# A change to a kernel

A Trainium2 kernel in raw Bass. Each change is traced through the code before it is run; then its result is given, and at the end why.

## The inputs

The reference program's inputs, by name, type and shape:

~~~text
x: float32 [12500, 64]
src: int32 [200000]
dst: int32 [200000]
edge_attr_2: float32 [200000, 2]
edge_type_8: int32 [200000]
L0_gnn_W1: float32 [9, 64, 64]
L0_gnn_root1: float32 [64, 64]
L0_gnn_b1: float32 [64]
L0_gnn_W2: float32 [9, 64, 64]
L0_gnn_root2: float32 [64, 64]
L0_gnn_b2: float32 [64]
L1_gnn_W1: float32 [8, 64, 64]
L1_gnn_root1: float32 [64, 64]
L1_gnn_b1: float32 [64]
L1_gnn_W2: float32 [8, 64, 64]
L1_gnn_root2: float32 [64, 64]
L1_gnn_b2: float32 [64]
~~~

## The kernel

This version passes the check below. Lines that stand in the diff are not repeated here, as marked.

~~~python
from contextlib import ExitStack
import concourse.bass as bass
from concourse import mybir
FP32 = mybir.dt.float32
INT32 = mybir.dt.int32
ALU = mybir.AluOpType
ACT = mybir.ActivationFunctionType
AX = mybir.AxisListType
NODES, EDGES, D = 12500, 200000, 64
P = 128
WINDOW = 128
ROWS = -(-NODES // P)
NODES_UP = ROWS * P
GROUP = 14
CHUNK = 2
CHUNKS = GROUP // CHUNK
GROUPS = -(-EDGES // (P * GROUP))
PAIRS = GROUPS // 2
TILES = GROUPS * GROUP
ACC_ROWS = NODES_UP + WINDOW
SPLINE_K, RELATIONS = 9, 8
LAYER_K = [SPLINE_K, SPLINE_K, RELATIONS, RELATIONS]
# ... lines 23 to 33 stand in the diff
    with ctx:
        def sb(name, shape, dt=FP32):
# ... lines 36 to 51 stand in the diff
        A_sb = sb("A_sb", [P, SPLINE_K * D])
# ... lines 53 to 66 stand in the diff
        bias_sb = [sb(f"bias{l}", [P, D]) for l in range(LAYERS)]
        ident = sb("ident", [P, P])
        node_i = sb("node_i", [P, WINDOW], INT32)
        node = sb("node", [P, WINDOW])
        eps = sb("eps", [P, 1])
        zeros = sb("zeros", [P, D])
        least = sb("least", [P, 2, GROUPS])
        ends = sb("ends", [GROUPS, 2])
        ends_wide = sb("ends_wide", [GROUPS, 2, P])
        ends_i = sb("ends_i", [1, 2, GROUPS], INT32)
        span = sb("span", [1, GROUPS])
        tab = sb("tab", [1, GROUPS, 2], INT32)
        mean = sb("mean", [P, ROWS])
        var = sb("var", [P, ROWS])
        std = sb("std", [P, ROWS])
# ... lines 82 to 89 stand in the diff
        s_const = sem("s_const")
# ... lines 91 to 103 stand in the diff
        s_init = sem("s_init")
        s_acc_init = sem("s_acc_init")
        s_tab_min = sem("s_tab_min")
        s_tab_T = sem("s_tab_T")
        s_tab_ends = sem("s_tab_ends")
        s_tab_wide = sem("s_tab_wide")
        s_tab = sem("s_tab")
# ... lines 111 to 118 stand in the diff
        s_AT_sb = sem("s_AT_sb")
        s_O = sem("s_O")
        s_sum = sem("s_sum")
        s_acc_load = sem("s_acc_load")
        s_acc_store = sem("s_acc_store")
        s_out = sem("s_out")
        block = ctx.enter_context(nc.Block())
        def node_view(dram, a, b):
            return dram[0:NODES_UP, :].rearrange("(p r) f -> p r f", r=ROWS)[:, a:b, :]
        def counter(eng, name):
            reg = eng.alloc_register(name)
            eng.reg_mov(reg, 0)
# ... lines 131 to 155 stand in the diff
                    start = eng.value_load(tab[0:1, bass.ds(g, 1), 0:1].rearrange("p a b -> p (a b)"),
                                           min_val=0, max_val=NODES)
                    count = eng.value_load(tab[0:1, bass.ds(g, 1), 1:2].rearrange("p a b -> p (a b)"),
                                           min_val=1, max_val=MAX_PASSES)
                    eng.reg_mov(first_row, start)
# ... lines 161 to 185 stand in the diff
            eng.wait_ge(s_pool, 1)
# ... lines 187 to 195 stand in the diff
                        eng.wait_ge(s_index, group + 1)
# ... lines 197 to 203 stand in the diff
        def _(eng):
            eng.wait_ge(s_root_zero, 1)
            for l in range(LAYERS):
                full, rest = divmod(LAYER_K[l] * D, P)
                eng.dma_start(root_sb[l][0:D, 0:D], roots[l]).then_inc(s_weights, 16)
                eng.dma_start(root_sb[l][D:P, D:2 * D], roots[l]).then_inc(s_weights, 16)
                eng.dma_start(bias_sb[l][:, :], biases[l].rearrange("(a f) -> a f", a=1).to_broadcast([P, D]))\
                   .then_inc(s_weights, 16)
                eng.dma_start(W_sb[l][:, 0:full, :],
                              weights[l][0:full * P, :].rearrange("(c p) f -> p c f", p=P)).then_inc(s_weights, 16)
# ... lines 214 to 280 stand in the diff
        @block.tensor
        def _(eng):
# ... lines 283 to 290 stand in the diff
                for t in range(n):
                    r = b * BATCH + 2 * t
                    last = eng.transpose(AT[:, b % 2, t * P:(t + 1) * P],
                                         h[:, r:r + 2, :].rearrange("p r f -> p (r f)"), ident[:, :])
                last.then_inc(s_hT, 1)
            def root_batch(l, b):
                eng.wait_ge(s_hT_sb, l * BATCHES + b + 1)
                if b >= 2:
                    eng.wait_ge(s_init, l * BATCHES + b - 1)
                n = min(BATCH, ROWS - b * BATCH) // 2
                for t in range(n):
                    last = eng.matmul(O[:, b % 2, t * 2 * D:(t + 1) * 2 * D], hT_sb[:, b % 2, t * P:(t + 1) * P],
                                      root_sb[l][:, :], start=True, stop=True)
                last.then_inc(s_root, 1)
            def group_tables():
                eng.wait_ge(s_tab_min, 1)
                for i in range(2):
                    last = eng.transpose(AT[0:GROUPS, 0, i * P:(i + 1) * P], least[:, i, :], ident[:, :])
                last.then_inc(s_tab_T, 1)
                eng.wait_ge(s_tab_ends, 1)
                for i in range(2):
                    last = eng.matmul(O[:, 0, i * P:i * P + GROUPS], ends_wide[:, i, :], ident[0:GROUPS, 0:GROUPS],
                                      start=True, stop=True)
# ... lines 314 to 321 stand in the diff
                    last = eng.transpose(AT[0:rest, 1, 0:P], A_sb[:, full * P:full * P + rest], ident[:, :])
# ... lines 323 to 330 stand in the diff
                if rest:
                    last = eng.matmul(O[:, 0, 0:D], AT_sb[0:rest, full, :], W_sb[l][0:rest, full, :],
                                      start=False, stop=True)
                last.then_inc(s_O, 1)
            passes = counter(eng, "tensor_passes")
            for l in range(LAYERS):
                if l == 0:
                    group_tables()
# ... lines 339 to 373 stand in the diff
        @block.vector
        def _(eng):
            steps = [0]
            def step(ins):
                steps[0] += 1
                ins.then_inc(s_v, 1)
            def settled():
                eng.wait_ge(s_v, steps[0])
            for l in range(LAYERS):
                step(eng.memset(root_sb[l][:, :], 0.0))
# ... lines 384 to 399 stand in the diff
                    step(eng.tensor_scalar(mean[:, a:b], mean[:, a:b], 1.0 / D, None, MUL))
# ... lines 401 to 418 stand in the diff
                settled()
                by_group = rel[:, :].rearrange("p (g t) -> p g t", t=GROUP)
                step(eng.tensor_reduce(least[:, 0, :], by_group, AX.X, ALU.min))
                eng.tensor_reduce(least[:, 1, :], by_group, AX.X, MAX).then_inc(s_tab_min, 1)
                eng.wait_ge(s_tab_T, 1)
                step(eng.tensor_reduce(ends[:, 0:1], AT[0:GROUPS, 0, 0:P], AX.X, ALU.min))
                step(eng.tensor_reduce(ends[:, 1:2], AT[0:GROUPS, 0, P:2 * P], AX.X, MAX))
                settled()
                eng.tensor_copy(ends_wide[:, :, :], ends[:, :].unsqueeze(2).to_broadcast([GROUPS, 2, P]))\
                   .then_inc(s_tab_ends, 1)
                eng.wait_ge(s_tab_wide, 1)
                step(eng.tensor_tensor(by_group, by_group,
                                       O[:, 0, 0:GROUPS].unsqueeze(2).to_broadcast([P, GROUPS, GROUP]), SUB))
                step(eng.tensor_copy(ends_i[0:1, :, :],
                                     O[0:1, 0, 0:2 * P].rearrange("p (a g) -> p a g", a=2)[:, :, 0:GROUPS]))
                settled()
                step(eng.tensor_tensor(ends_i[0:1, 1, :], ends_i[0:1, 1, :], ends_i[0:1, 0, :], SUB))
                step(eng.tensor_copy(tab[0:1, :, 0], ends_i[0:1, 0, :]))
                settled()
                step(eng.tensor_scalar(ends_i[0:1, 1, :], ends_i[0:1, 1, :], WINDOW.bit_length() - 1, None,
                                       ALU.arith_shift_right))
                settled()
# ... lines 441 to 497 stand in the diff
                    eng.tensor_tensor(acc_init[:, r0:r1, :],
# ... lines 499 to 508 stand in the diff
                        count = eng.value_load(tab[0:1, bass.ds(g, 1), 1:2].rearrange("p a b -> p (a b)"),
# ... lines 510 to 520 stand in the diff
                                eng.tensor_tensor(S[:, t0:t1, :],
                                                  node[:, :].unsqueeze(1).to_broadcast([P, CHUNK, WINDOW]),
# ... lines 523 to 545 stand in the diff
def kernel(**inputs):
    import numpy as np
    import concourse.bacc as bacc
    from concourse.bass_utils import run_bass_kernel_spmd
    def by_tile(a, fill):
        a = np.asarray(a)
        up = np.full((TILES * P,) + a.shape[1:], fill, a.dtype)
        up[:EDGES] = a
        up = up.reshape((GROUPS, P, GROUP) + a.shape[1:])
        return np.ascontiguousarray(np.moveaxis(up, 1, 0)).reshape((P, TILES) + a.shape[1:])
    x = np.zeros((NODES_UP, D), np.asarray(inputs["x"]).dtype)
    x[:NODES] = inputs["x"]
    arrays = {
        "x": x,
        "src": by_tile(inputs["src"], 0),
        "dst": by_tile(inputs["dst"], NODES),
        "attr": np.ascontiguousarray(np.moveaxis(by_tile(inputs["edge_attr_2"], 0), 2, 1)),
        "etype": by_tile(inputs["edge_type_8"], 0),
    }
    for part in ("L0", "L1"):
        for n in ("1", "2"):
            w = np.asarray(inputs[f"{part}_gnn_W{n}"])
            arrays[f"W_{part}_{n}"] = np.ascontiguousarray(w.reshape(-1, D))
            arrays[f"root_{part}_{n}"] = np.ascontiguousarray(inputs[f"{part}_gnn_root{n}"])
            arrays[f"b_{part}_{n}"] = np.ascontiguousarray(inputs[f"{part}_gnn_b{n}"])
    nc = bacc.Bacc("TRN2", target_bir_lowering=False, num_devices=1)
    aps = {name: nc.dram_tensor(name, a.shape, mybir.dt.from_np(a.dtype), kind="ExternalInput").ap()
           for name, a in arrays.items()}
    out = nc.dram_tensor("out", (NODES_UP, D), FP32, kind="ExternalOutput").ap()
    layers = [f"{part}_{n}" for part in ("L0", "L1") for n in ("1", "2")]
    gnn_kernel(nc, aps["x"], aps["src"], aps["dst"], aps["attr"], aps["etype"],
               [aps["W_" + s] for s in layers], [aps["root_" + s] for s in layers],
               [aps["b_" + s] for s in layers], out)
    got = run_bass_kernel_spmd(nc, [arrays], core_ids=[0])
    return got.results[0]["out"][:NODES]
~~~

## The check

Each version is built for the chip and then run in the instruction-level simulator with its race detector on. The run must end, and the outputs must be finite and agree with the reference within bounds. A version can fail by a data race, a semaphore race, a deadlock, NaN or inf, wrong values, a read of memory that it has not written, or a refusal by the build. The simulator fills memory that was never written with NaN and refuses most reads of bytes that still belong to an earlier tile.

## Change 1, to the kernel above

~~~diff
--- before.py
+++ after.py
@@ -23,11 +23,14 @@
 LAYERS = len(LAYER_K)
 LAST_N = 1 << 17
 MAX_PASSES = -(-(NODES + 1) // WINDOW)
-HALVES = [(0, 48), (48, ROWS)]
+PARTS = [(0, 24), (24, 48), (48, 72), (72, ROWS)]
+LONGEST = max(b - a for a, b in PARTS)
 BATCH = 8
 BATCHES = -(-ROWS // BATCH)
 EPS = 1e-5
 MUL, ADD, SUB, MAX = ALU.mult, ALU.add, ALU.subtract, ALU.max
+BANK = 512
+SPLITS = {SPLINE_K: 2, RELATIONS: 1}
 assert GROUPS % 2 == 0 and GROUP % CHUNK == 0
 def gnn_kernel(nc, x, src, dst, attr, etype, weights, roots, biases, out):
     ctx = ExitStack()
@@ -36,16 +39,17 @@
             return ctx.enter_context(nc.sbuf_tensor(name, shape, dt))
         def sem(name):
             return ctx.enter_context(nc.semaphore(name))
-        table = [nc.dram_tensor(f"table{l}", (NODES_UP, D), FP32, kind="Internal").ap() for l in range(LAYERS)]
+        table = {l: nc.dram_tensor(f"table{l}", (NODES_UP, D), FP32, kind="Internal").ap() for l in (0, 2)}
         acc = [nc.dram_tensor(f"acc{l}", (ACC_ROWS, D), FP32, kind="Internal").ap() for l in range(LAYERS)]
         xres = sb("xres", [P, ROWS, D])
         h = sb("h", [P, ROWS, D])
-        coef = sb("coef", [P, TILES, SPLINE_K])
+        basis = sb("basis", [P, 2, TILES, 3])
         rel = sb("rel", [P, TILES])
         srcs = sb("srcs", [P, TILES + 2 * GROUP], INT32)
-        etypes = sb("etypes", [P, TILES], INT32)
+        relation = sb("relation", [P, TILES])
         rows = sb("rows", [P, 2, GROUP, D])
         index = sb("index", [P, 2, GROUP], INT32)
+        coef = sb("coef", [P, GROUP, SPLINE_K])
         relq = sb("relq", [P, GROUP])
         S = sb("S", [P, GROUP, WINDOW])
         M = sb("M", [P, GROUP, SPLINE_K * D])
@@ -53,14 +57,12 @@
         AT_sb = sb("AT_sb", [P, 5, P])
         acc_in = sb("acc_in", [P, D])
         acc_sum = sb("acc_sum", [P, D])
+        acc_init = sb("acc_init", [P, ROWS, D])
         flat = M[:, :, :].rearrange("p t n -> p (t n)")
         attr_sb = flat[:, 0:2 * TILES].rearrange("p (a t) -> p a t", a=2)
-        dst_sb = flat[:, 2 * TILES:3 * TILES].bitcast(INT32)
-        squares = flat[:, 3 * TILES:3 * TILES + (ROWS - 48) * D]
-        S_flat = S[:, :, :].rearrange("p t n -> p (t n)")
-        basis = [[attr_sb[:, 0, :], flat[:, 2 * TILES:3 * TILES], flat[:, 3 * TILES:4 * TILES]],
-                 [attr_sb[:, 1, :], S_flat[:, 0:TILES], flat[:, 4 * TILES:5 * TILES]]]
-        acc_init = flat[:, 0:ROWS * D].rearrange("p (r f) -> p r f", f=D)
+        etype_sb = flat[:, 2 * TILES:3 * TILES].bitcast(INT32)
+        squares = [flat[:, 3 * TILES + i * LONGEST * D:3 * TILES + (i + 1) * LONGEST * D] for i in range(2)]
+        dst_sb = acc_init[:, :, :].rearrange("p r f -> p (r f)")[:, 0:TILES].bitcast(INT32)
         hT_sb = sb("hT_sb", [P, 2, 4 * P])
         W_sb = [sb(f"W{l}", [P, 5, D]) for l in range(LAYERS)]
         root_sb = [sb(f"root{l}", [P, 2 * D]) for l in range(LAYERS)]
@@ -82,8 +84,8 @@
         A = ctx.enter_context(nc.psum_tensor("A", [P, 2, 1024], FP32))
         AT = ctx.enter_context(nc.psum_tensor("AT", [P, 2, 512], FP32))
         O = ctx.enter_context(nc.psum_tensor("O", [P, 2, 512], FP32))
-        s_x = [sem(f"s_x{i}") for i in range(2)]
-        s_acc_back = [sem(f"s_acc_back{i}") for i in range(2)]
+        s_x = [sem(f"s_x{i}") for i in range(len(PARTS))]
+        s_acc_back = [sem(f"s_acc_back{i}") for i in range(len(PARTS))]
         s_edges = [sem(f"s_edges_{n}") for n in ("src", "dst", "attr", "type")]
         s_weights = sem("s_weights")
         s_root_zero = sem("s_root_zero")
@@ -91,13 +93,14 @@
         s_pool = sem("s_pool")
         s_node = sem("s_node")
         s_v = sem("s_v")
+        s_basis = sem("s_basis")
         s_centred = sem("s_centred")
         s_squares = sem("s_squares")
-        s_squares_used = sem("s_squares_used")
         s_var = sem("s_var")
         s_std = sem("s_std")
         s_h = sem("s_h")
         s_table = sem("s_table")
+        s_finished = sem("s_finished")
         s_hT = sem("s_hT")
         s_hT_sb = sem("s_hT_sb")
         s_root = sem("s_root")
@@ -111,8 +114,8 @@
         s_index = sem("s_index")
         s_gathered = [[sem(f"s_gathered{a}_{c}") for c in range(CHUNKS)] for a in range(2)]
         s_rel = sem("s_rel")
+        s_coef = sem("s_coef")
         s_vec_chunk = sem("s_vec_chunk")
-        s_act_chunk = sem("s_act_chunk")
         s_chunk_free = sem("s_chunk_free")
         s_A_sb = sem("s_A_sb")
         s_AT = sem("s_AT")
@@ -131,25 +134,28 @@
             return reg
         @block.sync
         def _(eng):
-            for i, (a, b) in enumerate(HALVES):
+            eng.dma_start(dst_sb, dst).then_inc(s_edges[1], 16)
+            for i, (a, b) in enumerate(PARTS):
                 eng.dma_start(xres[:, a:b, :], node_view(x, a, b)).then_inc(s_x[i], 16)
+                if i == 0:
+                    eng.dma_start(attr_sb, attr).then_inc(s_edges[2], 16)
+            eng.dma_start(etype_sb, etype).then_inc(s_edges[3], 16)
             eng.dma_start(srcs[:, 0:TILES], src).then_inc(s_edges[0], 16)
             eng.dma_start(srcs[:, TILES:], src[:, 0:2 * GROUP]).then_inc(s_edges[0], 16)
-            eng.dma_start(dst_sb, dst).then_inc(s_edges[1], 16)
-            eng.dma_start(attr_sb, attr).then_inc(s_edges[2], 16)
-            eng.dma_start(etypes[:, :], etype).then_inc(s_edges[3], 16)
+            eng.dma_start(acc_in[:, :], x[0:P, :]).then_inc(s_acc_load, 16)
             passes = counter(eng, "sync_passes")
             first_row = counter(eng, "sync_first_row")
             stores = counter(eng, "sync_stores")
             sums = counter(eng, "sync_sums")
             for l in range(LAYERS):
-                for i, (a, b) in enumerate(HALVES):
-                    eng.wait_ge(s_h, 2 * l + i + 1)
-                    eng.dma_start(node_view(table[l], a, b), h[:, a:b, :]).then_inc(s_table, 16)
+                if l in table:
+                    for i, (a, b) in enumerate(PARTS):
+                        eng.wait_ge(s_h, len(PARTS) * (l // 2) + i + 1)
+                        eng.dma_start(node_view(table[l], a, b), h[:, a:b, :]).then_inc(s_table, 16)
                 eng.wait_ge(s_init, BATCHES * (l + 1))
-                eng.dma_start(node_view(acc[l], 0, ROWS), acc_init).then_inc(s_acc_init, 16)
-                eng.dma_start(acc[l][NODES_UP:ACC_ROWS, :], zeros[:, :]).then_inc(s_acc_init, 16)
-                eng.wait_ge(s_acc_init, 32 * (l + 1))
+                eng.dma_start(node_view(acc[l], 0, ROWS), acc_init[:, :, :]).then_inc(s_acc_init, 16)
+                eng.dma_start(acc[l][NODES_UP:ACC_ROWS, :], zeros[:, :]).then_inc(s_acc_store, 16)
+                eng.wait_ge(s_acc_init, 16 * (l + 1))
                 if l == 0:
                     eng.wait_ge(s_tab, 1)
                 with eng.Fori(0, GROUPS) as g:
@@ -161,25 +167,27 @@
                     with eng.Fori(0, count):
                         n = eng.snap(passes, min_val=0, max_val=LAST_N)
                         window = acc[l][bass.ds(eng.snap(first_row, min_val=0, max_val=NODES), WINDOW), :]
-                        eng.reg_mov(stores, n * 16)
-                        eng.reg_mov(sums, n + (l + 1))
+                        eng.reg_mov(stores, n * 16 + 16 * (l + 1))
+                        eng.reg_mov(sums, n + (l + 2))
                         eng.wait_ge(s_acc_store, stores)
                         eng.wait_ge(s_sum, sums)
                         eng.dma_start(acc_in[:, :], window).then_inc(s_acc_load, 16)
-                        eng.wait_ge(s_sum, n + (l + 2))
+                        eng.wait_ge(s_sum, n + (l + 3))
                         eng.dma_start(window, acc_sum[:, :]).then_inc(s_acc_store, 16)
                         eng.reg_add(passes, passes, 1)
                         eng.reg_add(first_row, first_row, WINDOW)
-                stored = eng.snap(eng.snap(passes, min_val=0, max_val=LAST_N) * 16)
-                eng.wait_ge(s_acc_store, stored)
-                eng.wait_ge(s_table, 32 * (l + 1))
+                n = eng.snap(passes, min_val=0, max_val=LAST_N)
+                eng.reg_mov(stores, n * 16 + 16 * (l + 1))
+                eng.wait_ge(s_acc_store, stores)
+                eng.sem_inc(s_finished, 1)
+                eng.wait_ge(s_table, 16 * len(PARTS) * (l // 2 + 1))
                 eng.wait_ge(s_root, BATCHES * (l + 1))
-                for i, (a, b) in enumerate(HALVES):
+                for i, (a, b) in enumerate(PARTS):
                     eng.dma_start(h[:, a:b, :], node_view(acc[l], a, b)).then_inc(s_acc_back[i], 16)
-            for i, (a, b) in enumerate(HALVES):
-                eng.wait_ge(s_h, 2 * LAYERS + i + 1)
+            for i, (a, b) in enumerate(PARTS):
+                eng.wait_ge(s_h, 2 * len(PARTS) + i + 1)
                 eng.dma_start(node_view(out, a, b), h[:, a:b, :]).then_inc(s_out, 16)
-            eng.wait_ge(s_out, 32)
+            eng.wait_ge(s_out, 16 * len(PARTS))
         @block.gpsimd
         def _(eng):
             eng.memset(ident[:, :], 0.0).then_inc(s_pool, 1)
@@ -187,9 +195,28 @@
             eng.affine_select(out=ident[:, :], in_=ident[:, :], compare_op=ALU.not_equal, fill=1.0,
                               base=0, pattern=[[-1, P]], channel_multiplier=1).then_inc(s_const, 1)
             eng.iota(node_i[:, :], pattern=[[1, WINDOW]], base=0, channel_multiplier=0).then_inc(s_const, 1)
+            b0, b1, b2 = (basis[:, :, :, i] for i in range(3))
+            eng.wait_ge(s_edges[2], 16)
+            eng.tensor_scalar(b0, attr_sb, 0.5, None, MUL).then_inc(s_pool, 1)
+            eng.tensor_tensor(b1, attr_sb, attr_sb, MUL).then_inc(s_pool, 1)
+            eng.wait_ge(s_pool, 3)
+            eng.tensor_tensor(b2, b0, attr_sb, MUL).then_inc(s_pool, 1)
+            eng.tensor_tensor(b1, attr_sb, b1, SUB).then_inc(s_pool, 1)
+            eng.wait_ge(s_pool, 5)
+            eng.tensor_tensor(b0, b2, attr_sb, SUB).then_inc(s_pool, 1)
+            eng.tensor_scalar(b1, b1, 0.5, None, ADD).then_inc(s_basis, 1)
+            eng.wait_ge(s_pool, 6)
+            eng.tensor_scalar(b0, b0, 0.5, None, ADD).then_inc(s_basis, 1)
+            eng.wait_ge(s_edges[3], 16)
+            eng.tensor_copy(relation[:, :], etype_sb).then_inc(s_basis, 1)
             groups = counter(eng, "gpsimd_groups")
             for l in range(LAYERS):
-                eng.wait_ge(s_table, 32 * (l + 1))
+                if l in table:
+                    source = table[l]
+                    eng.wait_ge(s_table, 16 * len(PARTS) * (l // 2 + 1))
+                else:
+                    source = acc[l - 1]
+                    eng.wait_ge(s_finished, l)
                 with eng.Fori(0, PAIRS):
                     for side in range(2):
                         group = eng.snap(groups, min_val=0, max_val=LAYERS * GROUPS)
@@ -197,7 +224,7 @@
                         eng.reg_add(groups, groups, 1)
                         for t in range(GROUP):
                             eng.indirect_dma_start(
-                                rows[:, side, t, :], None, table[l],
+                                rows[:, side, t, :], None, source,
                                 bass.IndirectOffsetOnAxis(ap=index[:, side, t:t + 1], axis=0),
                             ).then_inc(s_gathered[side][t // CHUNK], 16)
         @block.scalar
@@ -214,67 +241,60 @@
                 if rest:
                     eng.dma_start(W_sb[l][0:rest, full, :], weights[l][full * P:, :]).then_inc(s_weights, 16)
             def norm(done):
-                for i, (a, b) in enumerate(HALVES):
-                    eng.wait_ge(s_centred, 2 * done + i + 1)
-                    if i or done:
-                        eng.wait_ge(s_squares_used, 2 * done + i)
-                    eng.activation(squares[:, 0:(b - a) * D], h[:, a:b, :].rearrange("p r f -> p (r f)"),
+                for i, (a, b) in enumerate(PARTS):
+                    count = len(PARTS) * done + i
+                    eng.wait_ge(s_centred, count + 1)
+                    if count >= 2:
+                        eng.wait_ge(s_var, count - 1)
+                    eng.activation(squares[i % 2][:, 0:(b - a) * D], h[:, a:b, :].rearrange("p r f -> p (r f)"),
                                    ACT.Square).then_inc(s_squares, 1)
-                for i, (a, b) in enumerate(HALVES):
-                    eng.wait_ge(s_var, 2 * done + i + 1)
-                    eng.activation(std[:, a:b], var[:, a:b], ACT.Sqrt, bias=eps[:, 0:1], scale=1.0 / D)\
-                       .then_inc(s_std, 1)
+                    if i:
+                        deviation(done, i - 1)
+                deviation(done, len(PARTS) - 1)
+            def deviation(done, i):
+                a, b = PARTS[i]
+                eng.wait_ge(s_var, len(PARTS) * done + i + 1)
+                eng.activation(std[:, a:b], var[:, a:b], ACT.Sqrt, bias=eps[:, 0:1], scale=1.0 / D)                   .then_inc(s_std, 1)
             def evacuate_A(l, n):
                 eng.wait_ge(s_chunk_free, n * CHUNKS + CHUNKS)
-                eng.wait_ge(s_AT, n + l)
-                eng.activation(A_sb[:, 0:LAYER_K[l] * D].unsqueeze(1),
-                               A[:, bass.ds((n + 1) % 2, 1), 0:LAYER_K[l] * D], ACT.Copy).then_inc(s_A_sb, 1)
+                eng.wait_ge(s_AT, n + (l + 1))
+                banks, width = SPLITS[LAYER_K[l]], LAYER_K[l] * D
+                eng.activation(A_sb[:, 0:width].rearrange("p (b n) -> p b n", b=banks),
+                               A[:, bass.ds((n + 1) % 2, 1), 0:banks * BANK]
+                               .rearrange("p a (b n) -> p (a b) n", b=banks)[:, :, 0:width // banks],
+                               ACT.Copy).then_inc(s_A_sb, 1)
             def evacuate_AT(l, n):
                 full, rest = divmod(LAYER_K[l] * D, P)
-                eng.wait_ge(s_AT, n + (l + 1))
-                eng.wait_ge(s_O, n + l)
+                eng.wait_ge(s_AT, n + (l + 2))
+                eng.wait_ge(s_O, n + (l + 1))
                 last = eng.activation(AT_sb[:, 0:full, :].rearrange("p c n -> p (c n)"),
                                       AT[:, 0, 0:full * P], ACT.Copy)
                 if rest:
                     last = eng.activation(AT_sb[0:rest, full, :], AT[0:rest, 1, 0:P], ACT.Copy)
                 last.then_inc(s_AT_sb, 1)
             eng.wait_ge(s_node, 1)
+            eng.sem_inc(s_A_sb, 1)
+            eng.sem_inc(s_AT_sb, 1)
             passes = counter(eng, "scalar_passes")
             for l in range(LAYERS):
-                if l in (0, 2):
+                if l in table:
                     norm(l // 2)
                 for b in range(BATCHES):
                     eng.wait_ge(s_hT, l * BATCHES + b + 1)
                     if b >= 2:
                         eng.wait_ge(s_root, l * BATCHES + b - 1)
                     w = min(BATCH, ROWS - b * BATCH) * D
-                    eng.activation(hT_sb[:, b % 2, 0:w], AT[:, b % 2, 0:w], ACT.Copy).then_inc(s_hT_sb, 1)
+                    eng.activation(hT_sb[:, b % 2, 0:w], AT[:, b % 2, 0:w], ACT.Relu).then_inc(s_hT_sb, 1)
                 if l == 0:
                     eng.wait_ge(s_tab, 1)
-                if l in (0, 2):
-                    eng.wait_ge(s_tab, 2 + l // 2)
-                eng.wait_ge(s_acc_init, 32 * (l + 1))
-                k = LAYER_K[l] - 1
-                with eng.Fori(0, PAIRS) as pair:
-                    for side in range(2):
-                        g = eng.snap(pair * 2 + side, min_val=0, max_val=GROUPS - 1)
-                        count = eng.value_load(tab[0:1, bass.ds(g, 1), 1:2].rearrange("p a b -> p (a b)"),
-                                               min_val=1, max_val=MAX_PASSES)
-                        tile0 = eng.snap(g * GROUP, min_val=0, max_val=TILES - GROUP)
-                        with eng.Fori(0, count):
-                            n = eng.snap(passes, min_val=0, max_val=LAST_N)
-                            for c in range(CHUNKS):
-                                eng.wait_ge(s_gathered[side][c], pair * (16 * CHUNK) + 16 * CHUNK * (l * PAIRS + 1))
-                                eng.wait_ge(s_chunk_free, n * CHUNKS + (c + 1))
-                                for t in range(c * CHUNK, (c + 1) * CHUNK):
-                                    eng.activation(M[:, t, k * D:(k + 1) * D], rows[:, side, t, :], ACT.Copy,
-                                                   scale=coef[:, bass.ds(tile0 + t, 1), k:k + 1]
-                                                   .rearrange("p a b -> p (a b)")).then_inc(s_act_chunk, 1)
-                                if c == 1:
-                                    evacuate_A(l, n)
-                                if c == 3:
-                                    evacuate_AT(l, n)
-                            eng.reg_add(passes, passes, 1)
+                with eng.Fori(0, GROUPS) as g:
+                    count = eng.value_load(tab[0:1, bass.ds(g, 1), 1:2].rearrange("p a b -> p (a b)"),
+                                           min_val=1, max_val=MAX_PASSES)
+                    with eng.Fori(0, count):
+                        n = eng.snap(passes, min_val=0, max_val=LAST_N)
+                        evacuate_A(l, n)
+                        evacuate_AT(l, n)
+                        eng.reg_add(passes, passes, 1)
                 n = eng.snap(passes, min_val=0, max_val=LAST_N)
                 evacuate_A(l, n)
                 evacuate_AT(l, n)
@@ -283,8 +303,11 @@
             eng.wait_ge(s_const, 2)
             eng.wait_ge(s_node, 1)
             def transpose_batch(l, b):
-                half = 0 if (b + 1) * BATCH <= HALVES[0][1] else 1
-                eng.wait_ge(s_h, 2 * l + half + 1)
+                part = next(i for i, (lo, hi) in enumerate(PARTS) if b * BATCH < hi)
+                if l in table:
+                    eng.wait_ge(s_h, len(PARTS) * (l // 2) + part + 1)
+                else:
+                    eng.wait_ge(s_acc_back[part], 16 * l)
                 if b >= 2:
                     eng.wait_ge(s_hT_sb, l * BATCHES + b - 1)
                 n = min(BATCH, ROWS - b * BATCH) // 2
@@ -314,8 +337,8 @@
                 last.then_inc(s_tab_wide, 1)
             def transpose_A(l, n):
                 full, rest = divmod(LAYER_K[l] * D, P)
-                eng.wait_ge(s_A_sb, n + (l + 1))
-                eng.wait_ge(s_AT_sb, n + l)
+                eng.wait_ge(s_A_sb, n + (l + 2))
+                eng.wait_ge(s_AT_sb, n + (l + 1))
                 for c in range(full):
                     last = eng.transpose(AT[:, 0, c * P:(c + 1) * P], A_sb[:, c * P:(c + 1) * P], ident[:, :])
                 if rest:
@@ -323,8 +346,8 @@
                 last.then_inc(s_AT, 1)
             def project(l, n):
                 full, rest = divmod(LAYER_K[l] * D, P)
-                eng.wait_ge(s_AT_sb, n + (l + 1))
-                eng.wait_ge(s_sum, n + l)
+                eng.wait_ge(s_AT_sb, n + (l + 2))
+                eng.wait_ge(s_sum, n + (l + 1))
                 for c in range(full):
                     last = eng.matmul(O[:, 0, 0:D], AT_sb[:, c, :], W_sb[l][:, c, :],
                                       start=(c == 0), stop=(c == full - 1 and not rest))
@@ -339,35 +362,35 @@
                     eng.wait_ge(s_tab, 1)
                     eng.wait_ge(s_weights, 16 * sum(4 + (k * D % P > 0) for k in LAYER_K))
                     eng.sem_inc(s_chunk_free, CHUNKS)
+                    eng.sem_inc(s_AT, 1)
+                    eng.sem_inc(s_O, 1)
                 transpose_batch(l, 0)
                 for b in range(BATCHES):
                     if b + 1 < BATCHES:
                         transpose_batch(l, b + 1)
                     root_batch(l, b)
-                width = LAYER_K[l] * D
-                with eng.Fori(0, PAIRS) as pair:
-                    for side in range(2):
-                        count = eng.value_load(tab[0:1, bass.ds(pair * 2 + side, 1), 1:2]
-                                               .rearrange("p a b -> p (a b)"), min_val=1, max_val=MAX_PASSES)
-                        with eng.Fori(0, count):
-                            n = eng.snap(passes, min_val=0, max_val=LAST_N)
-                            buf = eng.snap(n % 2, min_val=0, max_val=1)
-                            eng.wait_ge(s_A_sb, n + l)
-                            for c in range(CHUNKS):
-                                eng.wait_ge(s_vec_chunk, n * CHUNKS + (c + 1))
-                                eng.wait_ge(s_act_chunk, n * GROUP + CHUNK * (c + 1))
-                                for t in range(c * CHUNK, (c + 1) * CHUNK):
-                                    for lo in range(0, width, 512):
-                                        hi = min(width, lo + 512)
-                                        last = eng.matmul(A[:, bass.ds(buf, 1), lo:hi].rearrange("p a n -> p (a n)"),
-                                                          S[:, t, :], M[:, t, lo:hi],
-                                                          start=(t == 0), stop=(t == GROUP - 1))
-                                last.then_inc(s_chunk_free, 1)
-                                if c == 1:
-                                    transpose_A(l, n)
-                                if c == 3:
-                                    project(l, n)
-                            eng.reg_add(passes, passes, 1)
+                banks, width = SPLITS[LAYER_K[l]], LAYER_K[l] * D // SPLITS[LAYER_K[l]]
+                with eng.Fori(0, GROUPS) as g:
+                    count = eng.value_load(tab[0:1, bass.ds(g, 1), 1:2].rearrange("p a b -> p (a b)"),
+                                           min_val=1, max_val=MAX_PASSES)
+                    with eng.Fori(0, count):
+                        n = eng.snap(passes, min_val=0, max_val=LAST_N)
+                        buf = eng.snap(n % 2, min_val=0, max_val=1)
+                        eng.wait_ge(s_A_sb, n + (l + 1))
+                        for c in range(CHUNKS):
+                            eng.wait_ge(s_vec_chunk, n * CHUNKS + (c + 1))
+                            for t in range(c * CHUNK, (c + 1) * CHUNK):
+                                for i in range(banks):
+                                    last = eng.matmul(A[:, bass.ds(buf, 1), i * BANK:i * BANK + width]
+                                                      .rearrange("p a n -> p (a n)"),
+                                                      S[:, t, :], M[:, t, i * width:(i + 1) * width],
+                                                      start=(t == 0), stop=(t == GROUP - 1))
+                            last.then_inc(s_chunk_free, 1)
+                            if c == 1:
+                                transpose_A(l, n)
+                            if c == 3:
+                                project(l, n)
+                        eng.reg_add(passes, passes, 1)
                 n = eng.snap(passes, min_val=0, max_val=LAST_N)
                 transpose_A(l, n)
                 project(l, n)
@@ -384,16 +407,21 @@
             settled()
             eng.memset(eps[:, :], EPS).then_inc(s_root_zero, 1)
             eng.memset(zeros[:, :], 0.0)
-            eng.memset(acc_in[:, :], 0.0)
             eng.memset(A[:, :, :], 0.0).then_inc(s_node, 1)
             eng.wait_ge(s_const, 2)
             step(eng.tensor_copy(node[:, :], node_i[:, :]))
+            eng.sem_inc(s_sum, 1)
+            eng.sem_inc(s_rel, 1)
             def wide(v, n):
                 return v.unsqueeze(2).to_broadcast([P, v.shape[1], n])
             def norm(done):
-                for i, (a, b) in enumerate(HALVES):
+                for i, (a, b) in enumerate(PARTS):
                     if not done:
                         eng.wait_ge(s_x[i], 16)
+                    else:
+                        eng.wait_ge(s_acc_back[i], 16 * 2)
+                        step(eng.scalar_tensor_tensor(out=xres[:, a:b, :], in0=h[:, a:b, :], scalar=0.0,
+                                                      in1=xres[:, a:b, :], op0=MAX, op1=ADD))
                     settled()
                     step(eng.tensor_reduce(mean[:, a:b], xres[:, a:b, :], AX.X, ADD))
                     settled()
@@ -401,18 +429,25 @@
                     settled()
                     eng.tensor_tensor(h[:, a:b, :], xres[:, a:b, :], wide(mean[:, a:b], D), SUB)\
                        .then_inc(s_centred, 1)
-                for i, (a, b) in enumerate(HALVES):
-                    eng.wait_ge(s_squares, 2 * done + i + 1)
-                    eng.tensor_reduce(var[:, a:b], squares[:, 0:(b - a) * D].rearrange("p (r f) -> p r f", f=D),
-                                      AX.X, ADD).then_inc(s_squares_used, 1)
-                    eng.wait_ge(s_squares_used, 2 * done + i + 1)
-                    eng.sem_inc(s_var, 1)
-                for i, (a, b) in enumerate(HALVES):
-                    eng.wait_ge(s_std, 2 * done + i + 1)
-                    step(eng.reciprocal(std[:, a:b], std[:, a:b]))
-                    settled()
-                    eng.scalar_tensor_tensor(out=h[:, a:b, :], in0=h[:, a:b, :], scalar=0.0,
-                                             in1=wide(std[:, a:b], D), op0=MAX, op1=MUL).then_inc(s_h, 1)
+                    if i:
+                        variance(done, i - 1)
+                    if i > 1:
+                        scaled(done, i - 2)
+                variance(done, len(PARTS) - 1)
+                scaled(done, len(PARTS) - 2)
+                scaled(done, len(PARTS) - 1)
+            def variance(done, i):
+                a, b = PARTS[i]
+                eng.wait_ge(s_squares, len(PARTS) * done + i + 1)
+                eng.tensor_reduce(var[:, a:b], squares[i % 2][:, 0:(b - a) * D].rearrange("p (r f) -> p r f", f=D),
+                                  AX.X, ADD).then_inc(s_var, 1)
+            def scaled(done, i):
+                a, b = PARTS[i]
+                eng.wait_ge(s_std, len(PARTS) * done + i + 1)
+                step(eng.reciprocal(std[:, a:b], std[:, a:b]))
+                settled()
+                eng.scalar_tensor_tensor(out=h[:, a:b, :], in0=h[:, a:b, :], scalar=0.0,
+                                         in1=wide(std[:, a:b], D), op0=MAX, op1=MUL).then_inc(s_h, 1)
             def group_tables():
                 eng.wait_ge(s_edges[1], 16)
                 step(eng.tensor_copy(rel[:, :], dst_sb))
@@ -441,57 +476,34 @@
                 step(eng.tensor_scalar(span[0:1, :], ends_i[0:1, 1, :], 1.0, None, ADD))
                 settled()
                 eng.tensor_copy(tab[0:1, :, 1], span[0:1, :]).then_inc(s_tab, 1)
-            def spline_coef():
-                eng.wait_ge(s_edges[2], 16)
-                for a in range(2):
-                    v = attr_sb[:, a, :]
-                    step(eng.scalar_tensor_tensor(out=basis[a][2], in0=v, scalar=0.5, in1=v, op0=MUL, op1=MUL))
-                    step(eng.scalar_tensor_tensor(out=basis[a][1], in0=v, scalar=-1.0, in1=v, op0=MUL, op1=MUL))
-                    settled()
-                    step(eng.scalar_tensor_tensor(out=basis[a][1], in0=basis[a][1], scalar=0.5, in1=v,
-                                                  op0=ADD, op1=ADD))
-                    settled()
-                    step(eng.scalar_tensor_tensor(out=basis[a][0], in0=basis[a][2], scalar=0.5, in1=v,
-                                                  op0=ADD, op1=SUB))
-                settled()
-                for i in range(3):
-                    for j in range(3):
-                        last = eng.tensor_tensor(coef[:, :, 3 * i + j], basis[0][i], basis[1][j], MUL)
-                last.then_inc(s_tab, 1)
-            def relation_coef():
-                eng.wait_ge(s_edges[3], 16)
-                for r in range(RELATIONS):
-                    last = eng.tensor_scalar(coef[:, :, r], etypes[:, :], float(r), None, ALU.is_equal)
-                last.then_inc(s_tab, 1)
+            def group_coef(l, tile0):
+                if LAYER_K[l] == SPLINE_K:
+                    return eng.tensor_tensor(
+                        coef[:, :, :].rearrange("p t (i j) -> p t i j", j=3),
+                        basis[:, 0, bass.ds(tile0, GROUP), :].unsqueeze(3).to_broadcast([P, GROUP, 3, 3]),
+                        basis[:, 1, bass.ds(tile0, GROUP), :].unsqueeze(2).to_broadcast([P, GROUP, 3, 3]), MUL)
+                return eng.tensor_tensor(
+                    coef[:, :, 0:RELATIONS],
+                    relation[:, bass.ds(tile0, GROUP)].unsqueeze(2).to_broadcast([P, GROUP, RELATIONS]),
+                    node[:, 0:RELATIONS].unsqueeze(1).to_broadcast([P, GROUP, RELATIONS]), ALU.is_equal)
             def flush(l, n):
-                eng.wait_ge(s_O, n + (l + 1))
-                eng.wait_ge(s_acc_load, n * 16)
+                eng.wait_ge(s_O, n + (l + 2))
+                eng.wait_ge(s_acc_load, n * 16 + 16)
                 eng.tensor_tensor(acc_sum[:, :], O[:, 0, 0:D], acc_in[:, :], ADD).then_inc(s_sum, 1)
             passes = counter(eng, "vector_passes")
             for l in range(LAYERS):
                 if l == 0:
+                    group_tables()
+                    norm(0)
                     eng.wait_ge(s_edges[0], 32)
                     for side in range(2):
                         eng.tensor_copy(index[:, side, :], srcs[:, side * GROUP:(side + 1) * GROUP])\
                            .then_inc(s_index, 1)
-                    norm(0)
-                    group_tables()
-                    spline_coef()
-                else:
-                    for i, (a, b) in enumerate(HALVES):
-                        eng.wait_ge(s_acc_back[i], 16 * l)
-                        if l in (1, 3):
-                            eng.tensor_scalar(h[:, a:b, :], h[:, a:b, :], 0.0, None, MAX).then_inc(s_h, 1)
-                        else:
-                            step(eng.scalar_tensor_tensor(out=xres[:, a:b, :], in0=h[:, a:b, :], scalar=0.0,
-                                                          in1=xres[:, a:b, :], op0=MAX, op1=ADD))
-                    if l == 2:
-                        norm(1)
-                if l == 0:
-                    eng.wait_ge(s_tab, 2)
                     eng.wait_ge(s_weights, 16 * sum(4 + (k * D % P > 0) for k in LAYER_K))
                 if l == 2:
-                    relation_coef()
+                    norm(1)
+                if l:
+                    eng.wait_ge(s_acc_init, 16 * l)
                 for b in range(BATCHES):
                     eng.wait_ge(s_root, l * BATCHES + b + 1)
                     r0, r1 = b * BATCH, min(ROWS, (b + 1) * BATCH)
@@ -499,10 +511,9 @@
                                       O[:, b % 2, 0:(r1 - r0) * D].rearrange("p (r f) -> p r f", f=D),
                                       bias_sb[l][:, :].unsqueeze(1).to_broadcast([P, r1 - r0, D]), ADD)\
                        .then_inc(s_init, 1)
-                eng.wait_ge(s_acc_init, 32 * (l + 1))
-                if l in (0, 2):
-                    eng.wait_ge(s_tab, 2 + l // 2)
-                ks = LAYER_K[l] - 1
+                if l == 0:
+                    eng.wait_ge(s_basis, 3)
+                ks = LAYER_K[l]
                 with eng.Fori(0, PAIRS) as pair:
                     for side in range(2):
                         g = eng.snap(pair * 2 + side, min_val=0, max_val=GROUPS - 1)
@@ -510,11 +521,13 @@
                                                min_val=1, max_val=MAX_PASSES)
                         tile0 = eng.snap(g * GROUP, min_val=0, max_val=TILES - GROUP)
                         n = eng.snap(passes, min_val=0, max_val=LAST_N)
-                        eng.wait_ge(s_rel, n + g + l * GROUPS)
+                        eng.wait_ge(s_rel, n + g + (l * GROUPS + 1))
                         eng.tensor_copy(relq[:, :], rel[:, bass.ds(tile0, GROUP)]).then_inc(s_rel, 1)
+                        group_coef(l, tile0).then_inc(s_coef, 1)
                         with eng.Fori(0, count):
                             n = eng.snap(passes, min_val=0, max_val=LAST_N)
-                            eng.wait_ge(s_rel, n + g + (l * GROUPS + 1))
+                            eng.wait_ge(s_rel, n + g + (l * GROUPS + 2))
+                            eng.wait_ge(s_coef, g + (l * GROUPS + 1))
                             for c in range(CHUNKS):
                                 t0, t1 = c * CHUNK, (c + 1) * CHUNK
                                 eng.wait_ge(s_chunk_free, n * CHUNKS + (c + 1))
@@ -523,23 +536,24 @@
                                                   relq[:, t0:t1].unsqueeze(2).to_broadcast([P, CHUNK, WINDOW]),
                                                   ALU.is_equal)
                                 eng.wait_ge(s_gathered[side][c], pair * (16 * CHUNK) + 16 * CHUNK * (l * PAIRS + 1))
-                                eng.tensor_tensor(
-                                    M[:, t0:t1, 0:ks * D].rearrange("p t (k f) -> p t k f", f=D),
-                                    rows[:, side, t0:t1, :].unsqueeze(2).to_broadcast([P, CHUNK, ks, D]),
-                                    coef[:, bass.ds(tile0 + t0, CHUNK), 0:ks].unsqueeze(3)
-                                    .to_broadcast([P, CHUNK, ks, D]), MUL).then_inc(s_vec_chunk, 1)
+                                for t in range(t0, t1):
+                                    last = eng.scalar_tensor_tensor(
+                                        out=M[:, t, 0:ks * D].rearrange("p (k f) -> p k f", f=D),
+                                        in0=rows[:, side, t:t + 1, :].to_broadcast([P, ks, D]), scalar=0.0,
+                                        in1=coef[:, t, 0:ks].unsqueeze(2).to_broadcast([P, ks, D]),
+                                        op0=MAX, op1=MUL)
+                                last.then_inc(s_vec_chunk, 1)
                             flush(l, n)
                             eng.wait_ge(s_vec_chunk, n * CHUNKS + CHUNKS)
                             eng.tensor_scalar(relq[:, :], relq[:, :], float(WINDOW), None, SUB).then_inc(s_rel, 1)
                             eng.reg_add(passes, passes, 1)
                         n = eng.snap(passes, min_val=0, max_val=LAST_N)
-                        eng.wait_ge(s_act_chunk, n * GROUP)
                         eng.wait_ge(s_vec_chunk, n * CHUNKS)
                         eng.tensor_copy(index[:, side, :], srcs[:, bass.ds(tile0 + 2 * GROUP, GROUP)])\
                            .then_inc(s_index, 1)
                 n = eng.snap(passes, min_val=0, max_val=LAST_N)
                 flush(l, n)
-            for i, (a, b) in enumerate(HALVES):
+            for i, (a, b) in enumerate(PARTS):
                 eng.wait_ge(s_acc_back[i], 16 * LAYERS)
                 eng.tensor_tensor(h[:, a:b, :], xres[:, a:b, :], h[:, a:b, :], ADD).then_inc(s_h, 1)
     return nc
~~~

### Trace

1. The diff in order.
   - Constants: `PARTS` (24, 24, 24, 26 rows), `LONGEST` = 26, `BANK`, `SPLITS`.
   - DRAM: `table` exists only for layers 0 and 2.
   - SBUF: `basis` and `relation` are new; `coef` shrinks to one group; `acc_init` becomes a real tensor with `dst_sb` inside it; `squares` becomes two slices of `M`.
   - Semaphores: `s_basis`, `s_finished`, `s_coef` added; `s_act_chunk`, `s_squares_used` gone.
   - sync: loads reordered, `acc_in` first filled from `x[0:P]`, the zeros DMA counted on `s_acc_store`, thresholds shifted.
   - gpsimd: spline basis, `relation`, gathers from `acc[l - 1]` in layers 1 and 3.
   - scalar: norm interleaved, Relu on `hT_sb`, M work removed, A evacuated from two banks.
   - tensor: two 288-column matmuls, seed increments, one group loop.
   - vector: norm interleaved, tables first, `group_coef`, all of `M`, shifted waits.

2. Space. GROUPS = ceil(200000/1792) = 112, TILES = 1568, ROWS = 98. Removed: 56448 + 6272 = 62720 bytes. Added: 37632 + 6272 + 504 + 25088 = 69496. The visible tensors sum to about 203900 bytes per partition against about 208 KiB. It fits with about 9000 bytes left. `squares` ends at 4704 + 2·26·64 = 8032 floats; `M` has 14·576 = 8064. Fits.

3. A's banks. `A` is [P, 2, 1024], two 2 KiB banks per buffer. Spline matmuls write 0:288 and 512:800, each inside one bank, `start` at t = 0 in each. The evacuation reads 0:1024 as (b n) with b = 2 and takes 0:288; strides 1024 and 512 merge because the first size is 1 (and 1024 = 2·512). `A_sb` as 2×288 is 576 in order. Relations: one 512-wide bank. Pass n writes buffer n%2 while scalar reads (n+1)%2, so banks are disjoint.

4. Pass pipeline, layer l, pass n. Seeds of 1 go to `s_A_sb`, `s_AT_sb`, `s_AT`, `s_O`, `s_sum`. Before pass n each holds 1+n+l.
   - `evacuate_A` waits `s_AT` n+l+1, met; `transpose_A` waits `s_A_sb` n+l+2 and `s_AT_sb` n+l+1; `evacuate_AT` waits `s_AT` n+l+2 and `s_O` n+l+1; `project` waits `s_AT_sb` n+l+2 and `s_sum` n+l+1; `flush` waits `s_O` n+l+2. For n = 0, l = 0: 1; 2 and 1; 2 and 1; 2 and 1; 2. A chain, no cycle.
   - Could a seed be confused with an engine increment? The first `transpose_A` needs `s_A_sb` 2, which needs `s_AT` 1, the seed. The same holds for `s_O` and `s_sum`. Closed.
   - Matmul into buffer n%2 waits `s_A_sb` n+l+1, the evacuation made in pass n−1, which read n%2. Correct.

5. Sync in that pipeline. The load waits `s_sum` n+l+2 (flush of pass n done with `acc_in`), the store waits n+l+3 (next flush, or the tail one). `flush` waits `s_acc_load` 16n+16: the initial load plus n. `s_acc_store` before pass n is 16n + 16(l+1), the zeros DMA of layers 0..l counted; every store of the previous layer was waited for, so only the zeros DMA is in flight at the first pass. Does the first flush of layer 1 overwrite `acc_sum` while the last store reads it? Vector first waits `s_root`, whose transposes wait `s_acc_back[part]`, loaded after `s_acc_store`. Closed; layer 2 has the same through norm(1).

6. First flush data. `acc_in` holds x rows, `O` a projection of A buffer 1, which is memset to 0. Finite, and the first store waits for `s_sum` 3, so this sum is never stored.

7. `s_rel`: before group g it is 1+n+g+112l, the first wait; after the copy +1, the second wait; each pass adds one. `s_coef` wants g+112l+1, exact. May `group_coef` overwrite `coef` while M instructions read it? Each pass ends with `wait_ge(s_vec_chunk, n * CHUNKS + CHUNKS)`. Closed.

8. Gpsimd basis. `s_pool` is 1 after the ident memset, 3 after b0 and b1, 5 after b2 and b1, 6 after b0. Each read of an earlier Pool result has its wait, including the write of b0 after b2 read it. Results: 0.5v²−v+0.5, −v²+v+0.5, 0.5v², equal to the old formulas. `s_basis` 3 needs all three increments; b2 is covered by the wait for 5. Vector waits it before writing `M`, where `attr_sb` and `etype_sb` live; squares start past both.

9. `group_coef`: in0 varies with i, in1 with j, giving coef 3i+j as before. Three free dims, as the old M instruction had; all in SBUF at partition 0. Relations compare with `node` 0..7, float against float.

10. M: `max(row, 0) * coef`. `table` rows are already nonnegative; `acc` rows of layers 1 and 3 get the missing relu. `node_view` keeps row = node, so `source` indices hold. `s_finished` reaches l after `acc[l-1]` is stored; nobody writes it later. Root transposes take raw `h` and scalar applies Relu, equal to relu before transposing; in layers 0 and 2 it changes nothing.

11. Norm. Vector: centre 0, centre 1, var 0, centre 2, var 1, scaled 0, centre 3, var 2, scaled 1, var 3, scaled 2, scaled 3. Scalar: square 0, square 1, dev 0, square 2 (`s_var` 1), dev 1, square 3 (`s_var` 2), dev 2, dev 3. No wait points forward. In norm(1), count 4 waits `s_var` 3, the reader of squares[0] for part 2. `s_h` reaches 4, then 8, then 9 to 12 at the end, matching the waits. Batches 0-2, 3-5, 6-8, 9-12 fall within the parts.

12. Removed waits. Vector no longer waits `s_tab` before `value_load` of `tab`. Is it ordered? Tensor waits `s_tab` 1 before any root batch, and vector waits `s_root` before the group loop. Closed. Vector no longer waits for this layer's `s_acc_init`; it overwrites `acc_init` only after `wait_ge(s_acc_init, 16 * l)`. `dst_sb` in `acc_init` is copied to `rel` and settled before the first init batch.
   `project` may write O bank 0 while batch 12 is being read? It follows `s_vec_chunk` of chunk 0, incremented by a later instruction of VectorE, whose queue the Trainium skill (PSUM page) calls strict FIFO; that page does not give completion order in those words. The batch read also has large work after it: the `relq` copy waits on semaphores, then S and M of four chunks. The printed design already covers S by the increment of the later M instruction. No failure follows.

13. `h` reload: waits `s_table` 64 in layers 0 and 1, 128 in 2 and 3 (four stores of 16 each in layers 0 and 2), and `s_root`. Gather counts are unchanged; `rows` is now read only by vector, so `s_vec_chunk` alone frees rows and index.

14. Weighing. No count, alias or shape fails. The riskiest access is the layer 1 and 3 gather straight from `acc[l - 1]`, closed by `eng.wait_ge(s_finished, l)` behind the full `s_acc_store` wait; next is `tab` read by vector, closed through `s_root`. The remaining doubt is the race detector's view of transitive orders such as O bank 0 in step 12. The forecast is a pass.

Verdict before the run: it passes the check (chance of passing: 85 in 100).

### Result

The version passed the check.

## Why change 1 passed

A near version deadlocked:

~~~text
DeadlockException: Deadlock detected!
simulate(): machine quiescent with 39 timeline(s) still parked — deadlock:
  core 0 I-1451: parked on SemWait { wait: SyncWait { sync_type: semaphore, id: 123, ant_name: Some("s_h"), wait_mode: sem_ge_imm, wait_value: Some(1), wait_reg: None }, receive_overhead_ns: 29 }
  core 0 I-2601: parked on SemWait { wait: SyncWait { sync_type: semaphore, id: 122, ant_name: Some("s_std"), wait_mode: sem_ge_imm, wait_value: Some(1), wait_reg: None }, receive_overhead_ns: 7 }
  core 0 I-472: parked on SemWait { wait: SyncWait { sync_type: semaphore, id: 124, ant_name: Some("s_table"), wait_mode: sem_ge_imm, wait_value: Some(6
~~~

From that version to this one:

~~~diff
--- before.py
+++ after.py
@@ -249,8 +249,11 @@
                     eng.activation(squares[i % 2][:, 0:(b - a) * D], h[:, a:b, :].rearrange("p r f -> p (r f)"),
                                    ACT.Square).then_inc(s_squares, 1)
-                for i, (a, b) in enumerate(PARTS):
-                    eng.wait_ge(s_var, len(PARTS) * done + i + 1)
-                    eng.activation(std[:, a:b], var[:, a:b], ACT.Sqrt, bias=eps[:, 0:1], scale=1.0 / D)\
-                       .then_inc(s_std, 1)
+                    if i:
+                        deviation(done, i - 1)
+                deviation(done, len(PARTS) - 1)
+            def deviation(done, i):
+                a, b = PARTS[i]
+                eng.wait_ge(s_var, len(PARTS) * done + i + 1)
+                eng.activation(std[:, a:b], var[:, a:b], ACT.Sqrt, bias=eps[:, 0:1], scale=1.0 / D)                   .then_inc(s_std, 1)
             def evacuate_A(l, n):
                 eng.wait_ge(s_chunk_free, n * CHUNKS + CHUNKS)
~~~

The place where the pass could most easily have broken is the interleaved norm. VectorE now runs `scaled(done, i - 2)` inside its part loop. Its order is centre 0, centre 1, variance 0, centre 2, variance 1, scaled 0, centre 3. `scaled(0, 0)` waits for `s_std` 1, ahead of centre 3.

In the near version ScalarE issued all four Squares before any Sqrt. The Square of part 3 waits for `s_centred` 4, which only centre 3 gives. The Sqrt that raises `s_std` to 1 came behind it on the same queue. Each engine therefore waited for something queued behind the other's wait.

The message shows this: I-2601 parked on `s_std` at 1, with I-1451 on `s_h` at 1 and a wait on `s_table` behind it. The ScalarE wait on `s_centred` is not in the printed part, so that half is read from the code.

The call `deviation(done, i - 1)` under `if i:` keeps the order right. Sqrt 0 follows Square 1 and needs only `s_var` 1, which variance 0 gives before scaled 0. Sqrt 1 and Sqrt 2 likewise precede the scaled step that needs them.

The deciding rule comes from the code: each engine takes its waits in program order, so the two orders must admit a common schedule. The simulator pass does not show a chip run (not run).

The trace in hindsight. The forecast was right. Step 11 decided it: it wrote out both engines' orders, with "square 1, dev 0, square 2" against "var 1, scaled 0, centre 3", which is the pair the near version broke.



Step 12 rested partly on a guess: for O bank 0 it leaned on the FIFO statement, on later VectorE work and on the printed design. The run settles that the race detector accepts that order, not what a chip does. It also settles step 14's doubt about transitive orders as the detector sees them.

To carry over. When a two-engine pipeline is interleaved on one engine, write both engines' instruction orders side by side, and check that no wait on one needs an increment queued behind a wait for the other's later step.
